# A change to a kernel

A Trainium2 kernel in raw Bass. Each change is traced through the code before it is run; then its result is given, and at the end why.

## The inputs

From the reference program:

~~~python
kernel_name = 'mk_conv_attn_hybrid_d2_conv_nchw384_r4_ec6125'
~~~

The reference program's inputs, by name, type and shape:

~~~text
x: float32 [16, 96, 16, 16]
L0_conv_weight_coord: float32 [1, 4, 2]
L0_conv_radius: float32 [1, 4, 1, 1]
L0_conv_weights: float32 [1, 96, 4]
L1_attn_w_attn: float32 [96, 288]
L1_attn_w_proj: float32 [96, 96]
L1_ffn_W1: float32 [384, 96]
L1_ffn_b1: float32 [384]
L1_ffn_W2: float32 [96, 384]
L1_ffn_b2: float32 [96]
~~~

## The kernel

This version passes the check below. Parts that the changes do not touch are left out, as marked.

~~~python
from contextlib import ExitStack
import numpy as np
import concourse.bass as bass
from concourse import mybir
F32 = mybir.dt.float32
BF16 = mybir.dt.bfloat16
ALU = mybir.AluOpType
ACT = mybir.ActivationFunctionType
AX = mybir.AxisListType
ds = bass.ds
P = 128
B, C, SIDE = 16, 96, 16
T = SIDE * SIDE
NT = T // P
HEADS = 6
HD = C // HEADS
KSIZE = 11
POINTS = 4
PAIRS = B // 2
HID = 4 * C
HC = HID // P
QGROUPS = 5
GB = B // QGROUPS
GT = GB * T
HALF = GT // 2
GN_GROUP = 3
W1_ROWS = HID // QGROUPS
W2_ROWS = C // QGROUPS
GN_EPS, LN_EPS, Q_EPS, QB = 1e-5, 1e-5, 1e-5, 128.0
NEG = -1e30
SLOTS = [(0, 0), (0, 1), (0, 2), (1, 0), (1, 1), (2, 0)]
KROWS = len(SLOTS) * HD
GN_COLS = [slice(0, 4), slice(4, B)]
LN2_COLS = [slice(g * GB * NT, min(g + 2, QGROUPS) * GB * NT) for g in range(0, QGROUPS, 2)]
RING = 6
def shape_constants():
# ... lines 37 to 43 left out
    for half in range(NT):
# ... lines 45 to 50 left out
    lay = lambda t: np.tile(t.reshape(NT, P, 1, HD), (1, 1, 2 * HEADS, 1)).transpose(1, 0, 2, 3).reshape(P, -1)
# ... lines 52 to 56 left out
N_GRID = SIDE + NT * SIDE
N_ROPE = NT * 2 * C
O_COS, O_SIN, O_SAME = N_GRID, N_GRID + N_ROPE, N_GRID + 2 * N_ROPE
N_CONST = O_SAME + C
def build(nc, x, weight_coord, radius, conv_w, w_attn, w_proj, w1, b1, w2, b2, const, out):
    x_v = x.rearrange("b c h w -> c b (h w)")
    out_v = out.rearrange("b c h w -> c b (h w)")
    with ExitStack() as ctx:
        def sb(name, shape, dt=F32):
            return ctx.enter_context(nc.sbuf_tensor(name, shape, dt))
        def sem(name):
            return ctx.enter_context(nc.semaphore(name))
# ... lines 69 to 121 left out
        ln2_rstd = sb("ln2_rstd", [P, B * NT])
        w1_in = sb("w1_in", [P, HC, C])
        w1_b = sb("w1_b", [C, HID])
        w2_in = sb("w2_in", [C, HID])
        w2_b = sb("w2_b", [P, HC, C])
        w_sum = sb("w_sum", [P, 2, QGROUPS])
        w_mean = sb("w_mean", [P, 2, QGROUPS])
        b1_s = sb("b1_s", [P, HC])
        b2_s = sb("b2_s", [C, 1])
        warm = sb("warm", [1, 1])
        amax1 = sb("amax1", [P, 2 * HC])
        amax2 = sb("amax2", [P, 2])
        gmax1 = sb("gmax1", [P, 4])
        gmax2 = sb("gmax2", [P, 4])
        lim1 = sb("lim1", [P, 2, 4])
        lim2 = sb("lim2", [P, 4])
        parts_v = parts[0:C, :].rearrange("c (b s k n) -> c (b s) k n", b=B, s=2, k=3)
        wide = parts[:, :].bitcast(F32)
        n_y1 = 2 * HC * HALF
        y1_ring = wide[:, 0:2 * n_y1].rearrange("p (s n) -> p s n", s=2)
        h_ring = wide[:, 2 * n_y1:4 * n_y1].rearrange("p (s n) -> p s n", s=2)
        x2t_ring = wide[0:C, 4 * n_y1:4 * n_y1 + 2 * GT].rearrange("p (s n) -> p s n", s=2)
        y2_ring = wide[0:C, 4 * n_y1 + 2 * GT:4 * n_y1 + 4 * GT].rearrange("p (s n) -> p s n", s=2)
        flat = xs_ring[:, :, :, :, :, :].rearrange("p s q t b c -> p (s q t b c)")
        out_ring = flat[0:C, 0:2 * GT].rearrange("p (s n) -> p s n", s=2)
        last_out = flat[0:C, 2 * (GT + GB * NT * C):2 * (GT + GB * NT * C) + T]
        x2_ring = flat[:, 2 * GT:2 * GT + 2 * GB * NT * C].rearrange("p (s t c) -> p s t c", s=2, c=C)
        bank = ctx.enter_context(nc.psum_tensor("bank", [P, 8, 512], F32))
        s_xall = [sem(f"s_xall{i}") for i in range(4)]
        s_small = sem("s_small")
        s_weights = sem("s_weights")
        s_xr = [sem(f"s_xr{i}") for i in range(2)]
        s_zero = sem("s_zero")
        s_ident = sem("s_ident")
        s_setup = sem("s_setup")
        s_id16 = sem("s_id16")
        s_vones = sem("s_vones")
        s_rinv = sem("s_rinv")
        s_cw = sem("s_cw")
        s_same = sem("s_same")
        s_ropet = sem("s_ropet")
        s_gsq = sem("s_gsq")
        s_gvar = sem("s_gvar")
        s_grid = sem("s_grid")
        s_kones = sem("s_kones")
        s_grid2 = sem("s_grid2")
        s_cone = sem("s_cone")
        s_toep = sem("s_toep")
        s_gst = sem("s_gst")
        s_gmv = sem("s_gmv")
        s_gps = sem("s_gps")
        s_gdve = sem("s_gdve")
        s_grstd = sem("s_grstd")
        s_wtr = sem("s_wtr")
        s_wcopy = sem("s_wcopy")
        s_wsum = sem("s_wsum")
        s_wps = sem("s_wps")
        s_wmean = sem("s_wmean")
        s_wcen = sem("s_wcen")
        s_wsign = sem("s_wsign")
        s_wready = sem("s_wready")
        s_xn = sem("s_xn")
        s_xnt = sem("s_xnt")
        s_xs = sem("s_xs")
        s_cv = sem("s_cv")
        s_tok = sem("s_tok")
        s_lnst = sem("s_lnst")
        s_lnmv = sem("s_lnmv")
        s_lnvar = sem("s_lnvar")
        s_lnrstd = sem("s_lnrstd")
        s_xl = sem("s_xl")
        s_xlt = sem("s_xlt")
        s_lt = sem("s_lt")
        s_qkv = sem("s_qkv")
        s_qk = sem("s_qk")
        s_vc = sem("s_vc")
        s_rcos = sem("s_rcos")
        s_rsin = sem("s_rsin")
# ... lines 200 to 239 left out
        s_clip1 = sem("s_clip1")
        s_h = sem("s_h")
        s_f2 = sem("s_f2")
        s_y2 = sem("s_y2")
# ... lines 244 to 256 left out
        def wait(eng, semaphore, count):
            if isinstance(count, int) and count <= 0:
                return
            eng.wait_ge(semaphore, count)
        def wait_apart(eng, semaphore, count):
            if not isinstance(count, int):
                eng.compute_val(count)
            eng.wait_ge(s_ident, 1)
            wait(eng, semaphore, count)
        def run(eng, step, first, unroll, laps, last, start=0):
            for n in range(start, first):
                step(0, n)
            with eng.Fori(0, laps) as i:
                for u in range(unroll):
                    step(i, first + u)
            for n in range(first + unroll * laps, last):
                step(0, n)
        A = dict(first=3, unroll=2, laps=2, last=PAIRS)
        BB = dict(start=2, first=2, unroll=RING, laps=2, last=B - 2)
        C_STEPS = QGROUPS + 2
# ... lines 277 to 287 left out
            def load_x(i, n0):
                wait(sp, s_cv, n0 - 1 + 2 * i)
                b = 2 * n0 + 4 * i
                sp.dma_start(x_ring[:, n0 % 2, :, :], x_v[:, ds(b, 2), :]).then_inc(s_xr[n0 % 2], 16)
# ... lines 292 to 295 left out
            def stack_image(i, n0):
                b, slot = n0 + RING * i, n0 % RING
                for r, (kp, qp) in enumerate(SLOTS):
                    q_part = parts[0:C, ds((b * 6 + qp) * T, T)]
                    src = bass.AP(q_part.tensor, q_part.offset, [q_part.ap[0], [(3 + kp - qp) * T, 2], [1, T]])
                    dst = stack[r * HD:(r + 1) * HD, slot, :, :, :].rearrange("d h s n -> d (h s n)")
                    sp.dma_start(dst, src).then_inc(s_stack[slot], 16)
            def stack_ready(i, n0):
                b = n0 + RING * i
                wait_apart(sp, s_p0, b + 1)
                wait(sp, s_p1, b + 1)
                wait(sp, s_p2, b + 1)
                wait(sp, s_sk, HEADS * (b - RING + 2))
            def max_row(i, n0):
                b, slot = n0 + RING * i, n0 % RING
                wait(sp, s_mtc, b + 1)
                for t in range(NT):
                    sp.dma_start(stack[KROWS:KROWS + 1, slot, :, 0, t * P:(t + 1) * P],
                                 nmax_t[t * HEADS:(t + 1) * HEADS, n0 % 2, :]).then_inc(s_mrow[slot], 16)
# ... lines 315 to 318 left out
            def step_b(i, n0):
                max_row(i, n0 - 3)
                stack_ready(i, n0)
                stack_image(i, n0)
# ... lines 323 to 336 left out
        def _(pool):
# ... lines 338 to 346 left out
            def gn_rstds(k):
                cols = GN_COLS[k]
                pool.wait_ge(s_gvar, k + 1)
                nc.gpsimd.tensor_tensor(gn_rstd[:, cols], gn_tmp[:, 2, cols], mhalf[0:C, cols],
                                        ALU.pow).then_inc(s_grstd, 1)
# ... lines 352 to 357 left out
            def rope(i, n0, u):
# ... lines 359 to 362 left out
                nc.gpsimd.tensor_tensor(rs_tmp[:].rearrange("p (n t) -> p n t", t=2), swapped,
                                        cst[:, O_SIN:O_SIN + N_ROPE].rearrange("p (n t) -> p n t", t=2),
                                        ALU.mult).then_inc(s_rsin, 1)
                wait(pool, s_rsin, b + 1)
                wait(pool, s_rcos, b + 1)
# ... lines 368 to 372 left out
            def third(i, n0, u):
                b = 2 * (n0 + 2 * i) + u
                wait(pool, s_p1, b + 1)
                nc.gpsimd.tensor_tensor(parts_v[:, ds(2 * b, 2), 2, :], rest_ring[:, u], parts_v[:, ds(2 * b, 2), 1, :],
                                        ALU.subtract).then_inc(s_p2, 1)
            def ln_rstds(i, n0):
                wait(pool, s_lnvar, n0 + 2 * i + 1)
                nc.gpsimd.tensor_tensor(ln_rstd[:, n0 % 2, :], ln_var[:, n0 % 2, :], mhalf[:, 0:4],
                                        ALU.pow).then_inc(s_lnrstd, 1)
            pool.wait_ge(s_ropet, 16)
            def step_a(i, n0):
                if n0 >= 1:
                    ln_rstds(i, n0 - 1)
                if n0 >= 2:
                    rope(i, n0 - 2, 0)
                if n0 >= 3:
                    third(i, n0 - 3, 1)
                if n0 >= 2:
                    rope(i, n0 - 2, 1)
                    third(i, n0 - 2, 0)
            run(pool, step_a, **A)
            def step_b(i, n0):
                for hp in range(3):
                    wait_apart(pool, s_exp, HEADS * (n0 + RING * i) + 2 * (hp + 1))
                    v = pt_ring[:, n0 % 2, 2 * hp:2 * hp + 2, 0:2 * P]
                    nc.gpsimd.affine_select(out=v, in_=v, compare_op=ALU.is_ge, fill=0.0, base=0,
                                            pattern=[[0, 2], [0, 2], [1, P]], channel_multiplier=-1).then_inc(s_sel, 1)
# ... lines 400 to 412 left out
            def second_rstd(k):
                cols = LN2_COLS[k]
                pool.wait_ge(s_l2var, k + 1)
                nc.gpsimd.tensor_tensor(ln2_rstd[:, cols], ln2_var[:, cols], mhalf[:, cols],
                                        ALU.pow).then_inc(s_l2rstd, 1)
            def second_norm(g):
                pool.wait_ge(s_l2rstd, g // 2 + 1)
                wait(pool, s_x2t, 2 * (g - 1))
                cols = slice(GB * NT * g, GB * NT * (g + 1))
                t_g = tok[:, GB * g:GB * (g + 1), :, :].rearrange("p b t c -> p (b t) c")
                nc.gpsimd.tensor_tensor(x2_ring[:, g % 2], t_g, ln2_mean[:, cols].unsqueeze(2).broadcast_to(
                    [P, GB * NT, C]), ALU.subtract).then_inc(s_x2m, 1)
                pool.wait_ge(s_x2m, g + 1)
                nc.gpsimd.tensor_tensor(x2_ring[:, g % 2], x2_ring[:, g % 2], ln2_rstd[:, cols].unsqueeze(
                    2).broadcast_to([P, GB * NT, C]), ALU.mult).then_inc(s_x2, 1)
            step_b(0, B - 2)
            second_rstd(0)
# ... lines 430 to 447 left out
        def _(act):
# ... lines 449 to 464 left out
            act.wait_ge(s_wtr, 2)
            nc.scalar.copy(w2_b[:].rearrange("p k c -> p (k c)"), bank[:, 7, 0:HC * C]).then_inc(s_wcopy, 1)
            def qkv_out(i, n0, u):
                b = 2 * (n0 + 2 * i) + u
                wait(act, s_qkv, b + 1)
                wait(act, s_rope, b - 1)
                nc.scalar.copy(qk_ring[:, u, :].rearrange("p (t c) -> p t c", t=NT),
                               bank[:, 5:7, 0:2 * C]).then_inc(s_qk, 1)
                nc.scalar.copy(v_all[:, ds(b, 1), :, :].rearrange("p o t c -> p (o t) c"),
                               bank[:, 5:7, 2 * C:3 * C]).then_inc(s_vc, 1)
            def first_parts(i, n0, u):
                b = 2 * (n0 + 2 * i) + u
                wait(act, s_qkt, b + 1)
                nc.scalar.copy(parts_v[:, ds(2 * b, 2), 0, :],
                               bank[0:C, 7, :].rearrange("c (s n) -> c s n", s=2)).then_inc(s_p0, 1)
            def ln_out(i, n0):
                q = n0 + 2 * i
                wait(act, s_xlt, q + 1)
                wait(act, s_qkv, 2 * q - 2)
                nc.scalar.copy(lt_ring[:, n0 % 2, :], bank[0:C, 4, :]).then_inc(s_lt, 1)
# ... lines 485 to 500 left out
            def max_out(i, n0):
                b = n0 + RING * i
                wait(act, s_mt, b + 1)
                prev = (n0 - 2) % RING
                wait(act, s_mrow[prev], 16 * NT * ((n0 - 2) // RING + i + 1))
                nc.scalar.copy(nmax_t[:, n0 % 2, :], bank[0:NT * HEADS, 2, 3 * P:4 * P]).then_inc(s_mtc, 1)
            def step_b(i, n0):
                b = n0 + RING * i
                s = n0 % 2
                def exps(hp):
                    for h in (2 * hp, 2 * hp + 1):
                        act.wait_ge(s_sk, HEADS * b + h + 1)
                        wait(act, s_pv, b - 1)
                        nc.scalar.activation(pt_ring[:, s, h, :], bank[:, 3 + h % 2, 0:T + P], ACT.Exp,
                                             scale=float(HD) ** -0.5).then_inc(s_exp, 1)
                if n0 < B:
                    exps(0)
                if n0 + 1 < B:
                    max_out(i, n0 + 1)
                if n0 >= 2:
                    wait(act, s_ont, b - 1)
                    wait(act, s_proj, b - 2)
                    nc.scalar.copy(ot_ring[:, s, :], bank[0:C, 6, 0:T]).then_inc(s_ontc, 1)
                if n0 < B:
                    nc.scalar.copy(v_ring[:, s, :, :, 0:HD].rearrange("p t h d -> p (t h) d"),
                                   v_all[:, ds(b, 1), :, :].rearrange("p o t (h d) -> p (o t h) d", d=HD)
                                   ).then_inc(s_v, 1)
                if 1 <= n0 <= B:
                    wait(act, s_pv, b)
                    wait(act, s_otr, b - 2)
                    nc.scalar.copy(o_ring[:, 1 - s, :], bank[0:C, 7, :]).then_inc(s_o, 1)
                if n0 < B:
                    exps(1)
                    exps(2)
# ... lines 535 to 539 left out
            first_parts(0, PAIRS - 2, 1)
            qkv_out(0, PAIRS - 1, 1)
            first_parts(0, PAIRS - 1, 0)
            act.wait_ge(s_wcen, 2)
            nc.scalar.activation(w1_b[:, 0:QGROUPS * W1_ROWS], w1_b[:, 0:QGROUPS * W1_ROWS], ACT.Sign)
            nc.scalar.activation(w2_b[:, :, 0:QGROUPS * W2_ROWS], w2_b[:, :, 0:QGROUPS * W2_ROWS],
                                 ACT.Sign).then_inc(s_wsign, 1)
            act.wait_ge(s_vones, 1)
            step_b(0, 0)
            first_parts(0, PAIRS - 1, 1)
            step_b(0, 1)
            run(act, step_b, **BB)
            def channel_major(g):
                for half in range(2):
                    act.wait_ge(s_x2t, 2 * g + half + 1)
                    wait(act, s_f1, 2 * HC * (g - 1))
                    nc.scalar.copy(x2t_ring[:, g % 2, half * HALF:(half + 1) * HALF],
                                   bank[0:C, 0, 0:HALF]).then_inc(s_x2c, 1)
            def hidden(g, r):
                act.wait_ge(s_f1, 2 * HC * g + r + 1)
                wait(act, s_h, 2 * (g - 1))
                nc.scalar.activation(y1_ring[:, g % 2, r * HALF:(r + 1) * HALF], bank[:, 1 + (2 * HC * g + r) % 3, 0:HALF],
                                     ACT.Identity, bias=b1_s[:, r % HC:r % HC + 1]).then_inc(s_y1, 1)
            def gelu(g, half):
                act.wait_ge(s_clip1, 2 * g + half + 1)
                wait(act, s_f2, 2 * (g - 1))
                cols = slice(half * HC * HALF, (half + 1) * HC * HALF)
                nc.scalar.activation(h_ring[:, g % 2, cols], y1_ring[:, g % 2, cols], ACT.Gelu,
                                     scale=lim1[:, g % 2, 0:1]).then_inc(s_h, 1)
            def output(g):
                for half in range(2):
                    act.wait_ge(s_f2, 2 * g + half + 1)
                    wait(act, s_out, g - 1)
                    nc.scalar.activation(y2_ring[:, g % 2, half * HALF:(half + 1) * HALF],
                                         bank[0:C, 4 + half, 0:HALF], ACT.Identity, bias=b2_s[:, 0:1]).then_inc(s_y2, 1)
            def hidden_half(g, half):
                for r in range(half * HC, (half + 1) * HC):
                    hidden(g, r)
            for n in range(B - 2, B + 1):
                step_b(0, n)
            nc.scalar.activation(warm[:], ones[0:1, 0:1], ACT.Gelu)
            channel_major(0)
            hidden_half(0, 0)
            step_b(0, B + 1)
            hidden_half(0, 1)
            channel_major(1)
            for n in range(1, C_STEPS):
                for half in range(2):
                    if n < QGROUPS:
                        hidden_half(n, half)
                    if n <= QGROUPS:
                        gelu(n - 1, half)
                if n + 1 < QGROUPS:
                    channel_major(n + 1)
                if n <= QGROUPS:
                    output(n - 1)
                if n == QGROUPS:
                    act.wait_ge(s_t2last, 1)
                    nc.scalar.copy(last_out, bank[0:C, 0, 0:T]).then_inc(s_last, 1)
        @block.vector
        def _(dve):
            dve.wait_ge(s_small, 16 * 3)
            nc.vector.reciprocal(nrinv[:, 0, :], rad_bc[:]).then_inc(s_rinv, 1)
            at = wc_bc[:].rearrange("p (q k) -> p q k", k=2)
            for k, cols in enumerate((slice(0, SIDE), slice(SIDE, N_GRID))):
                n = cols.stop - cols.start
                last = nc.vector.tensor_tensor(
                    grid_t[:, :, cols], cst[:, cols].unsqueeze(1).broadcast_to([P, POINTS, n]),
                    at[:, :, k].unsqueeze(2).broadcast_to([P, POINTS, n]), ALU.subtract)
            last.then_inc(s_grid, 1)
            dve.wait_ge(s_rinv, 1)
            nc.vector.tensor_scalar(nrinv[:, 1, :], nrinv[:, 0, :], -1.0, None, ALU.mult).then_inc(s_rinv, 1)
            dve.wait_ge(s_grid, 1)
            nc.vector.tensor_scalar(grid_n[:], grid_t[:], -1.0, None, ALU.mult).then_inc(s_grid, 1)
            def gn_channels(k):
                cols = GN_COLS[k]
                for b in range(cols.start, cols.stop):
                    if b % 4 == 0:
                        dve.wait_ge(s_xall[b // 4], 16)
                    nc.vector.bn_stats(gn_st[:, b, :], x_all[:, b, :]).then_inc(s_gst, 1)
                for b in range(cols.start, cols.stop):
                    dve.wait_ge(s_gst, b + 1)
                    last = nc.vector.bn_aggr(gn_mv[:, b, :], gn_st[:, b, :])
                last.then_inc(s_gmv, 1)
            def gn_means(k):
                cols = GN_COLS[k]
                dve.wait_ge(s_gps, 2 * k + 1)
                nc.vector.tensor_scalar(gn_mean[:, cols], bank[0:C, 4, cols], 1.0 / GN_GROUP, None,
                                        ALU.mult).then_inc(s_gdve, 1)
                dve.wait_ge(s_gdve, 3 * k + 1)
                nc.vector.tensor_tensor(gn_tmp[:, 0, cols], gn_mv[:, cols, 0], gn_mean[:, cols],
                                        ALU.subtract).then_inc(s_gdve, 1)
                dve.wait_ge(s_gdve, 3 * k + 2)
                nc.vector.tensor_tensor(gn_tmp[:, 1, cols], gn_tmp[:, 0, cols], gn_tmp[:, 0, cols],
                                        ALU.mult).then_inc(s_gdve, 1)
                dve.wait_ge(s_gdve, 3 * k + 3)
                nc.vector.tensor_tensor(gn_tmp[:, 0, cols], gn_tmp[:, 1, cols], gn_mv[:, cols, 1],
                                        ALU.add).then_inc(s_gsq, 1)
            def gn_vars(k):
                cols = GN_COLS[k]
                dve.wait_ge(s_gps, 2 * k + 2)
                nc.vector.tensor_scalar(gn_tmp[:, 2, cols], bank[0:C, 4, B + cols.start:B + cols.stop], 1.0 / GN_GROUP,
                                        GN_EPS, ALU.mult, ALU.add).then_inc(s_gvar, 1)
            gn_channels(0)
            dve.wait_ge(s_grid, 2)
            nc.vector.tensor_tensor(grid_t[:], grid_t[:], grid_n[:], ALU.max).then_inc(s_grid, 1)
            gn_means(0)
            dve.wait_ge(s_rinv, 2)
            dve.wait_ge(s_grid, 3)
            nc.vector.tensor_tensor(grid_t[:], grid_t[:], nrinv[:, 1, :].unsqueeze(2).broadcast_to(
                [P, POINTS, N_GRID]), ALU.mult).then_inc(s_grid, 1)
            gn_vars(0)
            dve.wait_ge(s_grid, 4)
            nc.vector.tensor_scalar(grid_t[:, :, SIDE:N_GRID], grid_t[:, :, SIDE:N_GRID], 1.0, None,
                                    ALU.add).then_inc(s_grid, 1)
            dve.wait_ge(s_grid, 5)
            def cone(p):
                gx = grid_t[:, p, 0:SIDE].unsqueeze(1).broadcast_to([P, NT * SIDE, SIDE])
                gy = grid_t[:, p, SIDE:N_GRID].unsqueeze(2).broadcast_to([P, NT * SIDE, SIDE])
                nc.vector.tensor_tensor(toep[:, p].rearrange("p t y x -> p (t y) x"), gx, gy,
                                        ALU.add).then_inc(s_cone, 1)
            def normalise(i, n0):
                j = n0 + 2 * i
                s = n0 % 2
                wait(dve, s_xnt, j - 1)
                for u in range(2):
                    b = 2 * j + u
                    last = nc.vector.tensor_scalar(xn_ring[:, s, u, :],
                                                   x_all[:, ds(b, 1), :].rearrange("c o n -> c (o n)"),
                                                   gn_mean[:, ds(b, 1)], gn_rstd[:, ds(b, 1)], ALU.subtract, ALU.mult)
                last.then_inc(s_xn, 1)
            def weigh(i, n0):
                j, s = n0 + 2 * i, n0 % 2
                dve.wait_ge(s_xnt, j + 1)
                wait(dve, s_cv, j - 1)
                src = bank[:, s, 0:NT * 2 * C].rearrange("p (k c) -> p k c", c=C)
                for p in range(POINTS):
                    w = cw_bc[:, :, p].unsqueeze(1).broadcast_to([P, NT * 2, C])
                    last = nc.vector.tensor_tensor(xs_ring[:, s, p].rearrange("p t b c -> p (t b) c"), src, w, ALU.mult)
                last.then_inc(s_xs, 1)
            cone(0)
# ... lines 681 to 687 left out
            def cosines(i, n0, u):
                b = 2 * (n0 + 2 * i) + u
                dve.wait_ge(s_qk, b + 1)
                wait(dve, s_rope, b - 1)
                nc.vector.tensor_tensor(rc_ring[:, u, :], qk_ring[:, u, :], cst[:, O_COS:O_COS + N_ROPE],
                                        ALU.mult).then_inc(s_rcos, 1)
            def second_parts(i, n0, u):
                b = 2 * (n0 + 2 * i) + u
                dve.wait_ge(s_p0, b + 1)
                wait(dve, s_p2, b - 1)
                nc.vector.tensor_tensor(rest_ring[:, u], bank[0:C, 7, :].rearrange("c (s n) -> c s n", s=2),
                                        parts_v[:, ds(2 * b, 2), 0, :], ALU.subtract).then_inc(s_rest, 1)
                dve.wait_ge(s_rest, b + 1)
                nc.vector.tensor_copy(parts_v[:, ds(2 * b, 2), 1, :], rest_ring[:, u]).then_inc(s_p1, 1)
# ... lines 702 to 714 left out
            def ln_apply(i, n0):
                q, s = n0 + 2 * i, n0 % 2
                dve.wait_ge(s_lnrstd, q + 1)
                wait(dve, s_xlt, q - 1)
                for t in range(4):
                    last = nc.vector.tensor_scalar(
                        xl_ring[:, s, t, :], tok[:, ds(2 * q + t // 2, 1), t % 2, :].rearrange("p o c -> p (o c)"),
                        ln_mv[:, s, t, 0:1], ln_rstd[:, s, t:t + 1], ALU.subtract, ALU.mult)
                last.then_inc(s_xl, 1)
            def step_a(i, n0):
# ... lines 725 to 757 left out
            run(dve, step_a, start=2, **A)
            def maxima(i, n0, h):
                b = n0 + RING * i
                dve.wait_ge(s_sq, HEADS * b + h + 1)
                if h == 0:
                    wait(dve, s_mt, b - 1)
                for t in range(NT):
                    first = t * P
                    last = nc.vector.tensor_reduce(nmax[:, n0 % 2, HEADS * t + h:HEADS * t + h + 1],
                                                   bank[:, h % 3, first:first + (t + 1) * P],
                                                   op=ALU.max, axis=AX.X, negate=True)
                last.then_inc(s_max, 1)
            def second_stats(k):
                cols = LN2_COLS[k]
                even, odd = ln2_st[:, cols, 1], ln2_st[:, cols, 4]
                dve.wait_ge(s_l2st, cols.stop // NT)
                nc.vector.tensor_tensor(ln2_mean[:, cols], even, odd, ALU.add)
                nc.vector.tensor_tensor(ln2_tmp[:, 0, cols], even, odd, ALU.subtract)
                nc.vector.tensor_tensor(ln2_tmp[:, 1, cols], ln2_st[:, cols, 2], ln2_st[:, cols, 5],
                                        ALU.add).then_inc(s_l2mv, 1)
                dve.wait_ge(s_l2mv, 2 * k + 1)
                nc.vector.tensor_scalar(ln2_mean[:, cols], ln2_mean[:, cols], 0.5, None, ALU.mult)
                nc.vector.tensor_scalar(ln2_tmp[:, 1, cols], ln2_tmp[:, 1, cols], 1.0 / C, LN_EPS, ALU.mult, ALU.add)
                nc.vector.scalar_tensor_tensor(ln2_tmp[:, 2, cols], ln2_tmp[:, 0, cols], 0.25, ln2_tmp[:, 0, cols],
                                               ALU.mult, ALU.mult).then_inc(s_l2mv, 1)
                dve.wait_ge(s_l2mv, 2 * k + 2)
                nc.vector.tensor_tensor(ln2_var[:, cols], ln2_tmp[:, 1, cols], ln2_tmp[:, 2, cols],
                                        ALU.add).then_inc(s_l2var, 1)
            def step_b(i, n0):
                b = n0 + RING * i
                if n0 + 2 < B:
                    for h in range(2):
                        maxima(i, n0 + 2, h)
                if n0 + 2 < B:
                    for h in range(2, 4):
                        maxima(i, n0 + 2, h)
                if n0 >= 2:
                    dve.wait_ge(s_proj, b - 1)
                    t_b = tok[:, ds(b - 2, 1), :, :].rearrange("p o t c -> p (o t) c")
                    nc.vector.tensor_tensor(t_b, bank[:, 6, T:T + NT * C].rearrange("p (t c) -> p t c", t=NT), t_b,
                                            ALU.add).then_inc(s_res, 1)
                if 1 <= n0 <= B:
                    dve.wait_ge(s_otr, b)
                    o = bank[:, 5, 0:4 * C].rearrange("p (n k) -> p n k", k=2 * HD)
                    nc.vector.reciprocal(rsum[:], o[:, :, HD]).then_inc(s_rsum, 1)
                if n0 + 2 < B:
                    for h in range(4, HEADS):
                        maxima(i, n0 + 2, h)
                if 1 <= n0 <= B:
                    dve.wait_ge(s_rsum, b)
                    wait(dve, s_ont, b - 1)
                    nc.vector.tensor_tensor(o_norm[:].rearrange("p t (h d) -> p (t h) d", d=HD), o[:, :, 0:HD],
                                            rsum[:].unsqueeze(2).broadcast_to([P, NT * HEADS, HD]),
                                            ALU.mult).then_inc(s_on, 1)
                if n0 >= 2:
                    wait_apart(dve, s_res, b - 1)
                    for t in range(NT):
                        last = nc.vector.bn_stats(
                            ln2_st[:, ds(2 * (b - 2) + t, 1), :].rearrange("p o k -> p (o k)"),
                            tok[:, ds(b - 2, 1), t, :].rearrange("p o c -> p (o c)"))
                    last.then_inc(s_l2st, 1)
# ... lines 819 to 821 left out
            for h in range(2):
                maxima(0, 0, h)
            ln_apply(0, PAIRS - 1)
            cosines(0, PAIRS - 2, 1)
            for h in range(2, HEADS):
                maxima(0, 0, h)
            second_parts(0, PAIRS - 2, 0)
            for h in range(3):
                maxima(0, 1, h)
            cosines(0, PAIRS - 1, 0)
            second_parts(0, PAIRS - 2, 1)
            for h in range(3, HEADS):
                maxima(0, 1, h)
            dve.wait_ge(s_wps, 1)
            nc.vector.tensor_scalar(w_mean[0:C, 0, :], bank[0:C, 3, 0:QGROUPS], 1.0 / (W1_ROWS * C), None, ALU.mult)
            nc.vector.tensor_scalar(w_mean[:, 1, :], bank[:, 3, QGROUPS:2 * QGROUPS], 1.0 / (W2_ROWS * HID), None,
                                    ALU.mult).then_inc(s_wmean, 1)
            dve.wait_ge(s_wmean, 1)
            v1 = w1_b[:, 0:QGROUPS * W1_ROWS].rearrange("c (g r) -> c g r", g=QGROUPS)
            nc.vector.tensor_tensor(v1, v1, w_mean[0:C, 0, :].unsqueeze(2).broadcast_to([C, QGROUPS, W1_ROWS]),
                                    ALU.subtract).then_inc(s_wcen, 1)
            for k in range(HC):
                v2 = w2_b[:, k, 0:QGROUPS * W2_ROWS].rearrange("p (g r) -> p g r", g=QGROUPS)
                last = nc.vector.tensor_tensor(
                    v2, v2, w_mean[:, 1, :].unsqueeze(2).broadcast_to([P, QGROUPS, W2_ROWS]), ALU.subtract)
            last.then_inc(s_wcen, 1)
            nc.vector.memset(w1_b[:, QGROUPS * W1_ROWS:HID], 0.0)
# ... lines 849 to 855 left out
            def bounds(gmax, lim, signal, count):
                nc.vector.tensor_scalar(gmax[:, 2:3], gmax[:, 1:2], Q_EPS, None, ALU.add).then_inc(signal[0], 1)
                dve.wait_ge(signal[0], 3 * count - 2)
                nc.vector.reciprocal(gmax[:, 3:4], gmax[:, 2:3]).then_inc(signal[0], 1)
                top = (QB - Q_EPS) / QB
                nc.vector.tensor_scalar(lim[:, 1:2], gmax[:, 2:3], top, None, ALU.mult)
                nc.vector.tensor_scalar(lim[:, 2:3], gmax[:, 2:3], -top, None, ALU.mult).then_inc(signal[0], 1)
                dve.wait_ge(signal[0], 3 * count)
                nc.vector.tensor_scalar(lim[:, 0:1], gmax[:, 3:4], QB, None, ALU.mult).then_inc(signal[1], 1)
            def largest_hidden(g, r):
                dve.wait_ge(s_y1, 2 * HC * g + r + 1)
                return nc.vector.tensor_reduce(amax1[:, r:r + 1], y1_ring[:, g % 2, r * HALF:(r + 1) * HALF],
                                               op=ALU.max, axis=AX.X, apply_absolute_value=True)
            def hidden_bounds(g):
                dve.wait_ge(s_ar1, g + 1)
                wait(dve, s_h, 2 * (g - 1))
                bounds(gmax1[:, :], lim1[:, g % 2, :], (s_bd1, s_sc1), g + 1)
            second_stats(0)
            for n in range(B - 2, B + 1):
                step_b(0, n)
            second_stats(1)
            for r in range(HC):
                largest_hidden(0, r)
            step_b(0, B + 1)
            for r in range(HC, 2 * HC):
                last = largest_hidden(0, r)
            last.then_inc(s_am1, 1)
# ... lines 883 to 886 left out
            def output_max(g):
                y = y2_ring[:, g % 2, :]
                for half in range(2):
                    dve.wait_ge(s_y2, 2 * g + half + 1)
                    last = nc.vector.tensor_reduce(amax2[0:C, half:half + 1], y[:, half * HALF:(half + 1) * HALF],
                                                   op=ALU.max, axis=AX.X, apply_absolute_value=True)
                last.then_inc(s_am2, 1)
                dve.wait_ge(s_am2, g + 1)
                nc.vector.tensor_reduce(gmax2[0:C, 0:1], amax2[0:C, :], op=ALU.max, axis=AX.X).then_inc(s_gm2, 1)
            def scaled_output(g):
                y = y2_ring[:, g % 2, :]
                dve.wait_ge(s_sc2, g + 1)
                nc.vector.tensor_scalar(y, y, lim2[0:C, 1:2], lim2[0:C, 2:3], ALU.min, ALU.max).then_inc(s_clip2, 1)
                dve.wait_ge(s_clip2, g + 1)
                dve.wait_ge(s_t2t, g + 1)
                wait(dve, s_store[g % 2], 16 * (g // 2))
                for half in range(2):
                    cols = slice(half * HALF, (half + 1) * HALF)
                    last = nc.vector.scalar_tensor_tensor(out_ring[:, g % 2, cols], y[:, cols], lim2[0:C, 0:1],
                                                          bank[0:C, 6 + half, 0:HALF], ALU.mult, ALU.add)
                last.then_inc(s_out, 1)
            for n in range(1, C_STEPS):
                if n <= QGROUPS:
                    dve.wait_ge(s_sc1, n)
                    for half in range(2):
                        y = y1_ring[:, (n - 1) % 2, half * HC * HALF:(half + 1) * HC * HALF]
                        lim = lim1[:, (n - 1) % 2, :]
                        nc.vector.tensor_scalar(y, y, lim[:, 1:2], lim[:, 2:3], ALU.min, ALU.max).then_inc(s_clip1, 1)
                if 3 <= n <= QGROUPS:
                    scaled_output(n - 3)
                if n < QGROUPS:
                    for r in range(HC):
                        largest_hidden(n, r)
                if n >= 2:
                    output_max(n - 2)
                if n < QGROUPS:
                    for r in range(HC, 2 * HC):
                        last = largest_hidden(n, r)
                    last.then_inc(s_am1, 1)
# ... lines 926 to 930 left out
                if n < QGROUPS:
                    hidden_bounds(n)
                else:
                    scaled_output(n - 2)
        @block.tensor
        def _(pe):
            same = cst[0:C, O_SAME:O_SAME + C]
            pe.wait_ge(s_same, 16)
            def gn_mean_sums(k):
                cols = GN_COLS[k]
                pe.wait_ge(s_gmv, k + 1)
                nc.tensor.matmul(bank[0:C, 4, cols], same, gn_mv[:, cols, 0], start=True, stop=True).then_inc(s_gps, 1)
            def gn_var_sums(k):
                cols = GN_COLS[k]
                pe.wait_ge(s_gsq, k + 1)
                nc.tensor.matmul(bank[0:C, 4, B + cols.start:B + cols.stop], same, gn_tmp[:, 0, cols],
                                 start=True, stop=True).then_inc(s_gps, 1)
# ... lines 948 to 950 left out
            def transpose_pair(i, n0):
                j, s = n0 + 2 * i, n0 % 2
                pe.wait_ge(s_xn, j + 1)
                wait(pe, s_xs, j - 1)
                for t in range(NT):
                    for u in range(2):
                        k = 2 * t + u
                        last = nc.tensor.transpose(bank[:, s, k * C:(k + 1) * C], xn_ring[:, s, u, t * P:(t + 1) * P],
                                                   ident[0:C, 0:C])
                last.then_inc(s_xnt, 1)
            def convolve(i, n0, t, k):
                s = n0 % 2
                dst = bank[:, 2 + s, t * 2 * C:(t + 1) * 2 * C]
                for p in range(POINTS):
                    w = toep[:, p, k].rearrange("p y x -> p (y x)")[:, t * P:(t + 1) * P]
                    nc.tensor.matmul(dst, w, xs_ring[:, s, p, k].rearrange("p b c -> p (b c)"),
                                     start=(k == 0 and p == 0), stop=False)
                if k == NT - 1:
                    for u in range(2):
                        last = nc.tensor.matmul(dst[:, u * C:(u + 1) * C], x_ring[:, s, u, t * P:(t + 1) * P],
                                                ident[0:C, 0:C], start=False, stop=(u == 1))
                    return last
            def transpose_qk(i, n0, u):
                b = 2 * (n0 + 2 * i) + u
                pe.wait_ge(s_rope, b + 1)
                wait(pe, s_rest, b)
                for side in range(2):
                    for t in range(NT):
                        last = nc.tensor.transpose(bank[0:C, 7, side * T + t * P:side * T + (t + 1) * P],
                                                   qr_ring[:, u, (2 * t + side) * C:(2 * t + side + 1) * C], ident[:])
                last.then_inc(s_qkt, 1)
            def project_qkv(i, n0, u):
                b = 2 * (n0 + 2 * i) + u
                if u == 0:
                    pe.wait_ge(s_lt, n0 + 2 * i + 1)
                wait(pe, s_qk, b)
                wait(pe, s_vc, b)
                for t in range(NT):
                    last = nc.tensor.matmul(bank[:, 5 + t, 0:3 * C],
                                            lt_ring[:, n0 % 2, (2 * u + t) * P:(2 * u + t + 1) * P], wa[:],
                                            start=True, stop=True)
                last.then_inc(s_qkv, 1)
            def transpose_ln(i, n0):
                pe.wait_ge(s_xl, n0 + 2 * i + 1)
                wait(pe, s_lt, n0 + 2 * i)
                for t in range(4):
                    last = nc.tensor.transpose(bank[0:C, 4, t * P:(t + 1) * P], xl_ring[:, n0 % 2, t, :], ident[:])
                last.then_inc(s_xlt, 1)
            transpose_pair(0, 0)
            pe.wait_ge(s_weights, 16 * 6)
            for k in range(HC):
                last = nc.tensor.transpose(bank[0:C, 5, k * P:(k + 1) * P], w1_in[:, k, :], ident[:])
            last.then_inc(s_wtr, 1)
            for k in range(HC):
                last = nc.tensor.transpose(bank[:, 7, k * C:(k + 1) * C], w2_in[:, k * P:(k + 1) * P], ident[0:C, 0:C])
            last.then_inc(s_wtr, 1)
# ... lines 1007 to 1039 left out
            def scores_q(i, n0, h):
                b, slot = n0 + RING * i, n0 % RING
                if h == 0:
                    pe.wait_ge(s_stack[slot], 16 * len(SLOTS) * (n0 // RING + i + 1))
                wait(pe, s_max, HEADS * b + h - 2)
                if h == 2:
                    wait(pe, s_mtc, b)
                for t in range(NT):
                    first, size = t * P, (t + 1) * P
                    nc.tensor.matmul(bank[:, h % 3, first:first + size],
                                     stack[0:KROWS, slot, h, 0, t * P:(t + 1) * P],
                                     stack[0:KROWS, slot, h, 1, 0:size], start=True, stop=False)
                    last = nc.tensor.matmul(bank[:, h % 3, first + t * P:first + size], ident16[:], mask16[:],
                                            start=False, stop=True)
                last.then_inc(s_sq, 1)
            def scores_k(i, n0, hp):
                b, slot = n0 + RING * i, n0 % RING
                if hp == 0:
                    pe.wait_ge(s_mrow[slot], 16 * NT * (n0 // RING + i + 1))
                for e in range(2):
                    h = 2 * hp + e
                    wait(pe, s_exp, HEADS * b + h - 1)
                    nc.tensor.matmul(bank[:, 3 + e, P:P + T], stack[0:KROWS + 1, slot, h, 1, 0:P],
                                     stack[0:KROWS + 1, slot, h, 0, :], start=True, stop=True)
                    nc.tensor.matmul(bank[:, 3 + e, 0:P], stack[0:KROWS + 1, slot, h, 1, P:T],
                                     stack[0:KROWS + 1, slot, h, 0, P:T], start=True, stop=True).then_inc(s_sk, 1)
            def transpose_max(i, n0):
                b = n0 + RING * i
                pe.wait_ge(s_max, HEADS * (b + 1))
                wait(pe, s_mtc, b)
                nc.tensor.transpose(bank[0:NT * HEADS, 2, 3 * P:4 * P], nmax[:, n0 % 2, :], ident[:]).then_inc(s_mt, 1)
            def weighted_values(i, n0):
# ... lines 1072 to 1075 left out
                for g in range(2):
                    for t in range(NT):
                        for e in range(3):
                            h = 3 * g + e
                            rows = slice(2 * HD * e, 2 * HD * (e + 1))
                            w = v_ring[:, s, t, h, :]
                            if t == 0:
                                nc.tensor.matmul(bank[rows, 7, g * T:(g + 1) * T], w, pt_ring[:, s, h, P:P + T],
                                                 start=True, stop=False)
                            else:
                                last = nc.tensor.matmul(bank[rows, 7, g * T + P:(g + 1) * T], w,
                                                        pt_ring[:, s, h, 0:P], start=False, stop=True)
                last.then_inc(s_pv, 1)
            def transpose_o(i, n0):
                b, s = n0 + RING * i, n0 % 2
                pe.wait_ge(s_o, b + 1)
                wait(pe, s_on, b)
                for t in range(NT):
                    for g in range(2):
                        k = 2 * t + g
                        last = nc.tensor.transpose(bank[:, 5, k * C:(k + 1) * C],
                                                   o_ring[:, s, g * T + t * P:g * T + (t + 1) * P], ident[0:C, 0:C])
                last.then_inc(s_otr, 1)
            def transpose_norm(i, n0):
                b = n0 + RING * i
                pe.wait_ge(s_on, b + 1)
                wait(pe, s_res, b)
                for t in range(NT):
                    last = nc.tensor.transpose(bank[0:C, 6, t * P:(t + 1) * P], o_norm[:, t, :], ident[:])
                last.then_inc(s_ont, 1)
            def project_out(i, n0):
                b, s = n0 + RING * i, n0 % 2
                pe.wait_ge(s_ontc, b + 1)
                for t in range(NT):
                    last = nc.tensor.matmul(bank[:, 6, T + t * C:T + (t + 1) * C], ot_ring[:, s, t * P:(t + 1) * P],
                                            wp[:], start=True, stop=True)
                last.then_inc(s_proj, 1)
            def step_b(i, n0):
                for hp in range(3):
                    if n0 < B:
                        scores_k(i, n0, hp)
                    if n0 >= 2 and hp == 1:
                        project_out(i, n0 - 2)
                    if n0 + 2 < B:
                        for h in (2 * hp, 2 * hp + 1):
                            scores_q(i, n0 + 2, h)
                    if n0 + 1 < B and hp == 0:
                        transpose_max(i, n0 + 1)
                    if n0 >= 2 and hp == 0:
                        transpose_norm(i, n0 - 2)
                    if 1 <= n0 <= B and hp == 0:
                        weighted_values(i, n0 - 1)
                    if 1 <= n0 <= B and hp == 1:
                        transpose_o(i, n0 - 1)
            project_qkv(0, PAIRS - 2, 1)
            pe.wait_ge(s_id16, 1)
            pe.wait_ge(s_kones, 1)
            pe.wait_ge(s_xs, PAIRS)
            pe.wait_ge(s_tok, PAIRS)
            for h in range(3):
                scores_q(0, 0, h)
            transpose_ln(0, PAIRS - 1)
            for h in range(3, HEADS):
                scores_q(0, 0, h)
            transpose_qk(0, PAIRS - 2, 0)
            project_qkv(0, PAIRS - 1, 0)
            for h in range(2):
                scores_q(0, 1, h)
            transpose_max(0, 0)
            scores_q(0, 1, 2)
            transpose_qk(0, PAIRS - 2, 1)
            project_qkv(0, PAIRS - 1, 1)
            for h in range(3, HEADS):
# ... lines 1149 to 1153 left out
                             stop=True).then_inc(s_wps, 1)
            transpose_qk(0, PAIRS - 1, 0)
            pe.wait_ge(s_wmean, 1)
            pe.wait_ge(s_lt, PAIRS)
            step_b(0, 0)
            transpose_qk(0, PAIRS - 1, 1)
            pe.wait_ge(s_vc, B)
            pe.wait_ge(s_rest, B)
            step_b(0, 1)
            run(pe, step_b, **BB)
            def transpose_x2(g, half):
                pe.wait_ge(s_x2, g + 1)
                wait(pe, s_x2c, 2 * g + half)
                for t in range(3):
                    last = nc.tensor.transpose(bank[0:C, 0, t * P:(t + 1) * P], x2_ring[:, g % 2, 3 * half + t, :],
                                               ident[:])
                last.then_inc(s_x2t, 1)
            def first_product(g, half):
                pe.wait_ge(s_x2c, 2 * g + half + 1)
                for k in range(HC):
                    n = 2 * HC * g + half * HC + k
                    wait(pe, s_y1, n - 2)
                    nc.tensor.matmul(bank[:, 1 + n % 3, 0:HALF], w1_b[:, k * P:(k + 1) * P],
                                     x2t_ring[:, g % 2, half * HALF:(half + 1) * HALF],
                                     start=True, stop=True).then_inc(s_f1, 1)
            def second_product(g, half):
                pe.wait_ge(s_h, 2 * g + half + 1)
                wait(pe, s_y2, 2 * (g - 1) + half + 1)
                for k in range(HC):
                    r = half * HC + k
                    last = nc.tensor.matmul(bank[0:C, 4 + half, 0:HALF], w2_b[:, k, :],
                                            h_ring[:, g % 2, r * HALF:(r + 1) * HALF],
                                            start=(k == 0), stop=(k == HC - 1))
                last.then_inc(s_f2, 1)
            def residual(g):
                wait(pe, s_out, g)
                for half in range(2):
                    for t in range(3):
                        k = 3 * half + t
                        last = nc.tensor.transpose(bank[0:C, 6 + half, t * P:(t + 1) * P],
                                                   tok[:, GB * g + k // NT, k % NT, :], ident[:])
                last.then_inc(s_t2t, 1)
            for n in range(B - 2, B + 1):
                step_b(0, n)
            pe.wait_ge(s_max, HEADS * B)
            for half in range(2):
                transpose_x2(0, half)
            pe.wait_ge(s_mtc, B)
            pe.wait_ge(s_exp, HEADS * B)
            pe.wait_ge(s_wsign, 1)
            pe.wait_ge(s_wready, 1)
            first_product(0, 0)
            step_b(0, B + 1)
            first_product(0, 1)
            for half in range(2):
                transpose_x2(1, half)
            pe.wait_ge(s_on, B)
            pe.wait_ge(s_res, B)
            for n in range(1, C_STEPS):
                if n < QGROUPS:
                    first_product(n, 0)
                if n < QGROUPS:
                    first_product(n, 1)
                if n >= 2:
                    residual(n - 2)
                for half in range(2):
                    if n + 1 < QGROUPS:
                        transpose_x2(n + 1, half)
                    if n <= QGROUPS:
                        second_product(n - 1, half)
                if n == QGROUPS - 1:
                    pe.wait_ge(s_x2c, 2 * QGROUPS)
                    for t in range(NT):
                        last = nc.tensor.transpose(bank[0:C, 0, t * P:(t + 1) * P], tok[:, B - 1, t, :], ident[:])
                    last.then_inc(s_t2last, 1)
_INS = ["x", "L0_conv_weight_coord", "L0_conv_radius", "L0_conv_weights", "L1_attn_w_attn", "L1_attn_w_proj",
        "L1_ffn_W1", "L1_ffn_b1", "L1_ffn_W2", "L1_ffn_b2"]
def kernel(**inputs):
    import numpy as _np
    import concourse.bacc as _bacc
    from concourse import mybir as _mybir
    from concourse.bass_utils import run_bass_kernel_spmd as _run
    nc = _bacc.Bacc("TRN2", target_bir_lowering=False, num_devices=1)
    arrays, args = {}, []
    for name in _INS:
        a = _np.ascontiguousarray(inputs[name])
        arrays[f"in_{name}"] = a
        args.append(nc.dram_tensor(f"in_{name}", a.shape, _mybir.dt.from_np(a.dtype), kind="ExternalInput").ap())
    table = shape_constants()
    arrays["in_const"] = table
    args.append(nc.dram_tensor("in_const", table.shape, _mybir.dt.float32, kind="ExternalInput").ap())
    args.append(nc.dram_tensor("out_0", (B, C, SIDE, SIDE), _mybir.dt.float32, kind="ExternalOutput").ap())
    build(nc, *args)
    r = _run(nc, [arrays], core_ids=[0])
    return r.results[0]["out_0"]
~~~

## The check

Each version is built for the chip and then run in the instruction-level simulator with its race detector on. The run must end, and the outputs must be finite and agree with the reference within bounds. A version can fail by a data race, a semaphore race, a deadlock, NaN or inf, wrong values, a read of memory that it has not written, or a refusal by the build. The simulator fills memory that was never written with NaN and refuses most reads of bytes that still belong to an earlier tile. The race detector takes semaphore waits and drains, with what follows from them, as order. Queue order serves between TensorE's matmuls and transposes, except in the row-tile case below; on another engine it does not order a compute instruction's write after an earlier compute instruction's read, whatever the distance. It also counts as data races, when nothing orders them, two engines on one PSUM bank and 32-partition quadrant, reads included; two matmuls from different row tiles of one tiling mode into one bank and quadrant; and two Pool instructions in which different Q7 cores both read or both write the same 16 partitions, the cores being counted from each operand's start partition. A wait on an engine's compute instruction covers its earlier compute instructions. Most reads of SBUF or PSUM bytes last written under another tensor's name are refused, padding included.

## Change 1, to the kernel above

~~~diff
--- before.py
+++ after.py
@@ -164,13 +164,12 @@
         s_gvar = sem("s_gvar")
         s_grid = sem("s_grid")
         s_kones = sem("s_kones")
-        s_grid2 = sem("s_grid2")
         s_cone = sem("s_cone")
         s_toep = sem("s_toep")
         s_gst = sem("s_gst")
         s_gmv = sem("s_gmv")
         s_gps = sem("s_gps")
-        s_gdve = sem("s_gdve")
+        s_gnsteps = sem("s_gnsteps")
         s_grstd = sem("s_grstd")
         s_wtr = sem("s_wtr")
         s_wcopy = sem("s_wcopy")
@@ -589,10 +588,10 @@
                         hidden_half(n, half)
                     if n <= QGROUPS:
                         gelu(n - 1, half)
+                if n <= QGROUPS:
+                    output(n - 1)
                 if n + 1 < QGROUPS:
                     channel_major(n + 1)
-                if n <= QGROUPS:
-                    output(n - 1)
                 if n == QGROUPS:
                     act.wait_ge(s_t2last, 1)
                     nc.scalar.copy(last_out, bank[0:C, 0, 0:T]).then_inc(s_last, 1)
@@ -625,14 +624,14 @@
                 cols = GN_COLS[k]
                 dve.wait_ge(s_gps, 2 * k + 1)
                 nc.vector.tensor_scalar(gn_mean[:, cols], bank[0:C, 4, cols], 1.0 / GN_GROUP, None,
-                                        ALU.mult).then_inc(s_gdve, 1)
-                dve.wait_ge(s_gdve, 3 * k + 1)
+                                        ALU.mult).then_inc(s_gnsteps, 1)
+                dve.wait_ge(s_gnsteps, 3 * k + 1)
                 nc.vector.tensor_tensor(gn_tmp[:, 0, cols], gn_mv[:, cols, 0], gn_mean[:, cols],
-                                        ALU.subtract).then_inc(s_gdve, 1)
-                dve.wait_ge(s_gdve, 3 * k + 2)
+                                        ALU.subtract).then_inc(s_gnsteps, 1)
+                dve.wait_ge(s_gnsteps, 3 * k + 2)
                 nc.vector.tensor_tensor(gn_tmp[:, 1, cols], gn_tmp[:, 0, cols], gn_tmp[:, 0, cols],
-                                        ALU.mult).then_inc(s_gdve, 1)
-                dve.wait_ge(s_gdve, 3 * k + 3)
+                                        ALU.mult).then_inc(s_gnsteps, 1)
+                dve.wait_ge(s_gnsteps, 3 * k + 3)
                 nc.vector.tensor_tensor(gn_tmp[:, 0, cols], gn_tmp[:, 1, cols], gn_mv[:, cols, 1],
                                         ALU.add).then_inc(s_gsq, 1)
             def gn_vars(k):
@@ -786,10 +785,7 @@
             def step_b(i, n0):
                 b = n0 + RING * i
                 if n0 + 2 < B:
-                    for h in range(2):
-                        maxima(i, n0 + 2, h)
-                if n0 + 2 < B:
-                    for h in range(2, 4):
+                    for h in range(4):
                         maxima(i, n0 + 2, h)
                 if n0 >= 2:
                     dve.wait_ge(s_proj, b - 1)
@@ -1114,11 +1110,11 @@
                 for hp in range(3):
                     if n0 < B:
                         scores_k(i, n0, hp)
-                    if n0 >= 2 and hp == 1:
-                        project_out(i, n0 - 2)
                     if n0 + 2 < B:
                         for h in (2 * hp, 2 * hp + 1):
                             scores_q(i, n0 + 2, h)
+                    if n0 >= 2 and hp == 1:
+                        project_out(i, n0 - 2)
                     if n0 + 1 < B and hp == 0:
                         transpose_max(i, n0 + 1)
                     if n0 >= 2 and hp == 0:
~~~

### Trace

1. The hunks in order.
 - Semaphore list: `s_grid2` is removed and `s_gdve` becomes `s_gnsteps`. No buffer is touched.
 - ScalarE tail loop: `output(n - 1)` now precedes `channel_major(n + 1)`. This touches banks 4 and 5, bank 0, `y2_ring`, `x2t_ring`, `s_f2`, `s_out`, `s_y2`, `s_x2t`, `s_f1` and `s_x2c`.
 - `gn_means`: three increments and three waits use the new name.
 - VectorE `step_b`: loops `range(2)` and `range(2, 4)` merge into `range(4)`. This touches banks 0 to 2, `nmax`, `s_sq`, `s_mt` and `s_max`.
 - TensorE `step_b`: at hp = 1, `project_out(i, n0 - 2)` moves behind `scores_q` for h = 2, 3. This touches bank 6, banks 2 and 0, `s_ontc`, `s_proj`, `s_max`, `s_mtc` and `s_sq`.

2. Names. Does any printed line still use an old one? `s_grid2` appears only in its creation; the grid chain uses `s_grid`. `s_gdve` appears only in `gn_means`, where every use is renamed. For k = 0 the waits are 1, 2, 3. The increments are three per call, with the fourth operation going to `s_gsq`. For k = 1 the waits are 4, 5, 6 after three earlier increments, so the values fit. Omitted lines cannot be inspected for other uses.

3. VectorE merge. Old sequence for b' = n0 + 2: h = 0, 1, then h = 2, 3 under the identical condition `n0 + 2 < B`. New sequence: h = 0, 1, 2, 3. Nothing stood between the two loops, so the instruction stream is unchanged. The merge removes no wait.

4. TensorE move, order. At n0 = 2, hp = 1, the old stream was scores_k(2, hp 1), project_out(0), scores_q(4, h 2), scores_q(4, h 3). The new one puts project_out(0) last. Could the earlier scores_q wait on something that needs project_out?
 - scores_q(4, 2) waits `s_max` >= 24 and, for h = 2, `s_mtc` >= 4.
 - `s_max` 24 means all maxima of image 3, which VectorE issues in its step 1.
 - `s_mtc` 4 comes from `max_out(i, n0 + 1)` at ScalarE step 2. That call sits before ScalarE's `wait(act, s_ont, b - 1)` and needs `s_mt` 4, from transpose_max(3), issued by TensorE at hp = 0.
 - scores_q(4, 3) waits `s_max` >= 25, maxima(4, h 0). VectorE issues that before `dve.wait_ge(s_proj, b - 1)`.
 None of these depends on `s_proj` of this step. In the other direction, VectorE's maxima for h = 2, 3 need `s_sq`, which now comes even earlier. Image 8 (n0 = 2, i = 1) has the same shape. At n0 = 14 and later the scores_q calls vanish and the order is as before.

5. TensorE move, bank 6. project_out writes columns T to T + 2C of bank 6. ScalarE's read of columns 0 to T is closed by `pe.wait_ge(s_ontc, b + 1)`. VectorE's previous read of the projection was covered by `wait(pe, s_res, b)` in transpose_norm at hp = 0, which still precedes. scores_q writes only banks 2 and 0 there, so no accumulation group of bank 6 is open. The move is clean.

6. ScalarE swap, first trip n = 1. Does `output(0)` need anything that `channel_major(2)` provides? `output(0)` waits `act.wait_ge(s_f2, 2 * g + half + 1)`: `s_f2` >= 1 for half 0 and >= 2 for half 1. `s_f2` comes from `second_product`, once per call.

7. TensorE at n = 1 runs, after first_product(1, 0) and first_product(1, 1):
 - transpose_x2(2, 0), with `wait(pe, s_x2c, 2 * g + half)` = 4;
 - second_product(0, 0);
 - transpose_x2(2, 1), with `s_x2c` >= 5;
 - second_product(0, 1).
 `s_x2c` is incremented only by `channel_major`, two per call. Before the loop ScalarE ran channel_major(0) and channel_major(1), giving 4. So transpose_x2(2, 0) passes, and second_product(0, 0) passes once gelu(0, 0) has raised `s_h` to 1. `s_f2` becomes 1.

8. The fifth `s_x2c` increment is channel_major(2) half 0. In the old order ScalarE reached it right after gelu(0, 1); it needed `s_x2t` >= 5 (transpose_x2(2, 0), issued) and `s_f1` >= 6 (product of group 0, done). Then transpose_x2(2, 1) went on, second_product(0, 1) followed, and output(0) found `s_f2` = 2.

9. In the new order ScalarE goes from gelu(0, 1) to output(0). Half 0 passes on `s_f2` = 1, and `wait(act, s_out, g - 1)` has count -1, so it is skipped. Half 1 stops at `s_f2` >= 2. That increment is on second_product(0, 1), which stands in the TensorE stream behind `pe.wait_ge`-style wait `s_x2c` >= 5 of transpose_x2(2, 1). That wait needs channel_major(2), which stands behind output(0) half 1 on ScalarE. Each stream waits for the other: a two-engine cycle with `s_f2` fixed at 1 and `s_x2c` fixed at 4.

10. Could another path break the cycle? The TensorE wait is in its instruction stream ahead of second_product(0, 1). The Trainium skill's TensorE page allows only weight loads to be pulled ahead and keeps matmuls in program order, so second_product(0, 1) cannot complete `s_f2` around the blocked transpose. Timing does not matter, because the counts are absolute. No printed line elsewhere increments `s_x2c` or `s_f2`.

11. Can an earlier fault occur? The attention phase is unchanged apart from step 4, which closed. The new position of output(0) half 0 writes `y2_ring` slot 0 for the first time, reading bank 4 after the `s_f2` wait. VectorE's reader waits on `s_y2`, so this is ordered. Later trips would matter only if n = 1 finished.

12. Weighing. The renames, the merged loop and the TensorE move close. The ScalarE swap leaves a cycle that holds on every schedule at n = 1, ahead of any other tail work that could go wrong. The forecast is that the run stops with ScalarE at `s_f2` >= 2 and TensorE at `s_x2c` >= 5, and the remaining engines then wait behind them.

Verdict before the run: it deadlocks (chance of passing: 2 in 100).

### Result

The version deadlocked.

~~~text
DeadlockException: Deadlock detected!
simulate(): machine quiescent with 37 timeline(s) still parked — deadlock:
  core 0 I-1577: parked on SemWait { wait: SyncWait { sync_type: semaphore, id: 205, ant_name: Some("s_f2"), wait_mode: sem_ge_imm, wait_value: Some(2), wait_reg: None }, receive_overhead_ns: 8 }
  core 0 I-2936: parked on SemWait { wait: SyncWait { sync_type: semaphore, id: 197, ant_name: Some("s_y1"), wait_mode: sem_ge_imm, wait_value: Some(13), wait_reg: None }, receive_overhead_ns: 7 }
  core 0 I-411: parked on SemWait { wait: SyncWait { sync_type: semaphore, id: 214, ant_name: Some("s_out"), wait_mode: sem_ge_imm, wait_value: Some(1), wait_reg: None }, receive_overhead_ns: 0 }
[cut]
~~~

## Trying a fix

Step 9 of the trace found this: the printed `s_f2` >= 2 is ScalarE in `output(0)`, and TensorE needs `s_x2c` >= 5. `channel_major(n + 1)` must precede `output(n - 1)`; only that swap is undone. `s_y1` >= 13 fits `largest_hidden` or `first_product`; the message is cut.

~~~diff
--- before.py
+++ after.py
@@ -589,8 +589,8 @@
                     if n <= QGROUPS:
                         gelu(n - 1, half)
+                if n + 1 < QGROUPS:
+                    channel_major(n + 1)
                 if n <= QGROUPS:
                     output(n - 1)
-                if n + 1 < QGROUPS:
-                    channel_major(n + 1)
                 if n == QGROUPS:
                     act.wait_ge(s_t2last, 1)
~~~

`channel_major(2)` half 0 raises `s_x2c` to 5, TensorE passes `transpose_x2(2, 1)` and `second_product(0, 1)` brings `s_f2` to 2; trips 2 and 3 repeat this with larger counts. The patch adds no buffer, wait or increment. The attention phase already ran with the moved `project_out` and merged maxima up to the tail, so a hidden fault could only be a race not yet reported or a late value error, which is unlikely. Chance of passing: 97 in 100.

The patched version passed the check.

The pass shows that `channel_major(n + 1)` ahead of `output(n - 1)` is enough with TensorE's order as printed. "Must precede" is stricter than the counts: only half 0 of `channel_major(n + 1)`, which raises `s_x2c` for `transpose_x2(n + 1, 1)`, has to come before half 1 of `output(n - 1)`. The patch cures the deadlock and gives up the ScalarE swap; it was not run on a chip. Keeping the swap would mean placing `second_product(n - 1, 1)` before `transpose_x2(n + 1, 1)`, untested. One reading is false, "or `first_product`": TensorE, stopped at n = 1, cannot reach group 2, so `s_y1` >= 13 is `largest_hidden(2, 0)`.

## Why change 1 failed

The deciding rule comes from the code: absolute semaphore counts in in-order streams. Before the change, ScalarE served the next group's transposes before it asked for the second half of the current product, in the order in which TensorE issues them. A chip would hang too (not run): the Trainium skill's TensorE page lets only weight loads be pulled ahead, and its hang guide lists unsatisfiable waits as a cause.

The trace in hindsight. The forecast was right. Step 9 decided it, on the counts of step 7; both hold. The message shows the ScalarE side of the cycle; the TensorE side follows from the recount, 2 * 2 + 1 = 5. The result fits step 4: the run got past the attention steps up to the tail's n = 1, so the moved `project_out` did not block it, and the patched version passed with that move, the merged loop and the renames in place. Step 2 left open uses of the old semaphore names in omitted lines; the build reached simulation, so none stopped it.

To carry over. When two blocks on one engine swap places, write down the semaphore each block raises and the one it waits for, then check whether the other engine's stream places the awaited increment behind a wait that only the postponed block can satisfy.
